# A change to a kernel

A Trainium2 kernel in raw Bass. Each change is traced through the code before it is run; then its result is given, and at the end why.

## The inputs

The reference program's inputs, by name, type and shape:

~~~text
x: float32 [64, 64, 128]
ctx_1024: float32 [64, 64, 128]
mask_SxS2_ik0: int32 [64, 64]
mask_Bx1x1xS2_if1: int32 [64, 1, 1, 64]
L0_xattn_sa_wq: float32 [128, 128]
L0_xattn_sa_bq: float32 [128]
L0_xattn_sa_wk: float32 [128, 128]
L0_xattn_sa_bk: float32 [128]
L0_xattn_sa_wv: float32 [128, 128]
L0_xattn_sa_bv: float32 [128]
L0_xattn_sa_wo: float32 [128, 128]
L0_xattn_sa_bo: float32 [128]
L0_xattn_ca_wq: float32 [128, 128]
L0_xattn_ca_bq: float32 [128]
L0_xattn_ca_wk: float32 [128, 128]
L0_xattn_ca_bk: float32 [128]
L0_xattn_ca_wv: float32 [128, 128]
L0_xattn_ca_bv: float32 [128]
L0_xattn_ca_wo: float32 [128, 128]
L0_xattn_ca_bo: float32 [128]
L0_xattn_ff_w1: float32 [128, 512]
L0_xattn_ff_b1: float32 [512]
L0_xattn_ff_w2: float32 [512, 128]
L0_xattn_ff_b2: float32 [128]
L0_xattn_g1: float32 [128]
L0_xattn_b1: float32 [128]
L0_xattn_g2: float32 [128]
L0_xattn_b2: float32 [128]
L0_xattn_g3: float32 [128]
L0_xattn_b3: float32 [128]
L0_ffn_ln1_g: float32 [128]
L0_ffn_ln1_b: float32 [128]
L0_ffn_ln2_g: float32 [128]
L0_ffn_ln2_b: float32 [128]
L0_ffn_mha_wq: float32 [2, 128, 16, 8]
L0_ffn_mha_bq: float32 [2, 16, 8]
L0_ffn_mha_wk: float32 [2, 128, 16, 8]
L0_ffn_mha_bk: float32 [2, 16, 8]
L0_ffn_mha_wv: float32 [2, 128, 16, 8]
L0_ffn_mha_bv: float32 [2, 16, 8]
L0_ffn_mha_wo: float32 [2, 16, 8, 128]
L0_ffn_mha_bo: float32 [2, 128]
L0_ffn_mha_rw: float32 [128, 2]
L0_ffn_mha_rb: float32 [2]
L0_ffn_ffn_rw: float32 [128, 8]
L0_ffn_ffn_rb: float32 [8]
L0_ffn_fw1: float32 [8, 128, 256]
L0_ffn_fw2: float32 [8, 256, 128]
~~~

## The kernel

This version passes the check below. Parts that the changes do not touch are left out, as marked.

~~~python
from contextlib import ExitStack
import concourse.bass as bass
from concourse import mybir
from concourse.alu_op_type import AluOpType as ALU
ACT = mybir.ActivationFunctionType
AX = mybir.AxisListType
F32 = mybir.dt.float32
BF16 = mybir.dt.bfloat16
I32 = mybir.dt.int32
P = 128
B, S, D = 64, 64, 128
H, DK = 16, 8
GB = 8
NS = 2
NIT = B // GB // NS
T = GB * S
NT = T // P
NPAIR = GB // 2
HALF = H // 2
NJJ = HALF // 2
VW = DK + 1
VB = H * VW
NFF = 512 // P
NE, NC = 8, 256 // P
NA = 4
MASKED = -(2.0 ** 30)
SCALE = float(DK) ** -0.5
ADD, SUB, MUL = ALU.add, ALU.subtract, ALU.mult
CORES = ((0, 0), (1, 0), (0, 1), (1, 1), (0, 2), (0, 3), (1, 2), (1, 3))
NP = NPAIR * len(CORES)
NSLOT = 3
POOL_CST = 8 + NS + 3 + 4 + 2 * 3 + 4 + 4 + 2 + 2
DVE_CST = 23
GAINS = (2, 2, 2, 0, 0, 0, 0)
HEAVY = ("stats", "norm", "v", "mix", "logits", "probs", "mean")
GENERAL = [f"G{i}" for i in range(7 - 2 * NSLOT)]
SLOT_BANKS = {f"X{i}": divmod(i, 2) for i in range(2 * NSLOT)}
BANKS = GENERAL + list(SLOT_BANKS)
COPIES = {"turn": 1, "q": 1, "k": 2, "v": 4, "wo": 1, "mix": NT, "h": 1, "fo": 1, "logits": 1, "eh": 1, "eo": NT}
OUTSIDE = (1, 2, 3)
EPS = (1e-5,) * 5 + (1e-6,) * 2
AFTER_GAP = (0, 4)
NFLUSH = 5
class Signal:
    def __init__(self, sem, per_step, before):
        self.sem, self.per, self.before = sem, per_step, before
    def at(self, it, n):
        return it * self.per + (self.before + n)
def experts(s, of):
    units = [("eh", s, (of[0], c)) for c in range(NC)]
    for e in of:
        if e + 1 in of:
            units += [("eh", s, (e + 1, c)) for c in range(NC)]
        units.append(("eo", s, e))
    return units + [("fin", s, 0)] * (NE - 1 in of)
def schedule(turns=range(7)):
    order, banks = [], [BANKS[i] for i in turns]
    waiting = {"T": [], "N": []}
    def norm(s, k):
        return [("stats", s, k), None, None, ("norm", s, k)] + [("gain", s, (k, i)) for i in range(GAINS[k])]
    def kv(s, a):
        return [("k", s, a), ("v", s, a)]
    def start(s):
        return norm(s, 0) + [("turn", s, 0), ("q", s, 0), ("turn", s, 1)] + kv(s, 0)
    def after_self(s):
        return [("wo", s, 0)] + norm(s, 1) + [("turn", s, 2), ("q", s, 1), ("spread", s, 1)]
    def after_cross(s):
        return ([("wo", s, 1)] + norm(s, 2) + [("turn", s, 3)] + [("h", s, c) for c in range(NFF)] + [None, ("fo", s, 0)]
                + norm(s, 3) + norm(s, 4) + norm(s, 5)
                + [("turn", s, 4), None, ("mean", s, 0), None, ("logits", s, 0), None, ("probs", s, 0)])
    def after_mixed(s):
        return ([("mix", s, 1)] + norm(s, 6)
                + [("turn", s, 5), None, ("mean", s, 1), None, ("logits", s, 1), None, ("probs", s, 1)])
    def place(unit):
        bank = None
        if unit[0] in COPIES:
            bank = banks.pop(0)
            banks.append(bank)
        order.append((*unit, bank))
    def side(todo, but=()):
        if todo and todo[0] and todo[0][0] in but:
            return
        unit = todo.pop(0) if todo else None
        if unit:
            place(unit)
            if todo and todo[0] and todo[0][0] == "gain" and unit[0] != "gain":
                place(todo.pop(0))
    def take(slots):
        banks[:] = GENERAL + [b for slot in slots for b, (own, _) in SLOT_BANKS.items() if own == slot]
    def gap(chain, filler, using=None):
        assert not any(waiting.values())
        if using is None:
            take(range(NSLOT))
        chain, filler = [u for u in chain if u], list(filler)
        total, n = len(filler), len(chain)
        while chain or filler:
            side(chain)
            while filler and (total - len(filler)) * n < (n - len(chain)) * total:
                side(filler)
    def period(new, todo, late):
        t, n = (waiting[u].pop() if waiting[u] else None for u in ("T", "N"))
        if t is not None:
            order.append(("T", None, t, None))
        if n is not None:
            order.append(("N", None, n, None))
        side(todo, ("logits",))
        if new is not None:
            order.append(("S", 0, new, None))
        side(todo)
        if n is not None:
            order.append(("O", None, n, None))
        todo[:0] = late
        if t is not None:
            order.append(("H", None, t, None))
        if new is not None:
            order.append(("S", 1, new, None))
            waiting["T"].append(new)
        side(todo, HEAVY)
        if t is not None:
            order.append(("W", None, t, None))
            waiting["N"].append(t)
        side(todo, HEAVY)
    def core(k, early, late=(), last=()):
        todo = list(early)
        for i in range(NPAIR):
            n = NPAIR * k + i
            take([(n + 1 + j) % NSLOT for j in range(NSLOT - 1 - i)] if k in AFTER_GAP else [])
            period(NPAIR * k + i, todo, list(late) if i == 1 else list(last) if i == NPAIR - 1 else [])
        return todo
    def flush(todo, late=()):
        n = waiting["T"][0]
        take([(n + 1 + j) % NSLOT for j in range(NSLOT - 1)])
        while any(waiting.values()):
            period(None, todo, late)
            late = ()
    def rest(todo):
        for unit in todo:
            if unit:
                place(unit)
    gap(start(0)[:-1], experts(1, range(3)), banks)
    one = experts(1, [3])
    rest(core(0, [("v", 0, 0)] + start(1)[:1] + one[:-1] + start(1)[1:3] + one[-1:] + start(1)[3:]))
    place(("late", 0, 0))
    rest(core(1, kv(0, 1), after_self(0)))
    rest(core(2, kv(1, 1), after_self(1)))
    a = core(3, [], after_cross(0))
    e = experts(1, range(4, NE))
    flush(a, e[:NFLUSH])
    e, b = e[NFLUSH:], after_cross(1)
    cut, ahead = a.index(("fo", 0, 0)) + 1, b.index(("fo", 1, 0))
    rows0 = [u for u in a[cut:a.index(("turn", 0, 4))] if u]
    b0, h1 = [u for u in b[:ahead] if u and u[0] != "h"], [u for u in b[:ahead] if u and u[0] == "h"]
    gap(a[:cut] + b0[:1] + rows0[:1] + b0[1:2] + rows0[1:2] + e[:2] + b0[2:-1] + e[2:3] + rows0[2:3] + e[3:5]
        + rows0[3:4] + e[5:6] + b0[-1:] + rows0[4:5] + h1[:2] + rows0[5:] + h1[2:]
        + [("turn", 0, 4), ("q", 0, 2), ("mean", 0, 0), ("k", 0, 2), ("fo", 1, 0), ("logits", 0, 0)] + e[6:]
        + [("probs", 0, 0)], [])
    place(("fetch", 0, 0))
    b = core(4, [None, None, ("q", 0, 3), ("k", 0, 3), ("v", 0, 2), ("v", 0, 3)] + b[ahead + 1:])
    rest(core(5, b + [("q", 1, 2)] + kv(1, 2), [("mix", 0, 0)]))
    a = core(6, [("q", 1, 3)] + kv(1, 3), after_mixed(0))
    e = experts(0, range(NE))
    e = core(7, a, [("mix", 1, 0)], e[:NFLUSH]) + e[NFLUSH:]
    flush(e)
    gap(after_mixed(1), e)
    return order, banks
class Banks:
    def __init__(self, order):
        self.of, self.filled, self.copied = {}, dict.fromkeys(BANKS, 0), dict.fromkeys(BANKS, 0)
        self.after = []
        for unit, s, arg, bank in order:
            if bank:
                self.of[unit, s, arg] = (bank, self.filled[bank], self.copied[bank])
                self.filled[bank] += 1
                self.copied[bank] += COPIES[unit]
            self.after.append(dict(self.copied))
        self.experts = [(s, arg) for unit, s, arg, _ in order if unit == "eo"]
def build(nc, x, ctx_in, mask_sa, mask_ca, w, out):
    _, left = schedule()
    order, _ = schedule([BANKS.index(b) for b in left])
    end = [(*unit, BANKS[i % len(BANKS)] if unit[0] in COPIES else None)
           for i, unit in enumerate(experts(1, range(NE)))]
    step_uses, end_uses = Banks(order), Banks(end)
    uses = step_uses
    with ExitStack() as stack:
        def sb(name, shape, dt=F32):
            return stack.enter_context(nc.sbuf_tensor(name, shape, dt))
        def sbs(name, shape, dt=F32, n=NS):
            return [sb(f"{name}_{i}", shape, dt) for i in range(n)]
        def sem(name, per_step):
            s = Signal(stack.enter_context(nc.semaphore(name)), per_step, int(per_step > 0))
            if per_step:
                primed.append(s.sem)
            return s
        def sems(name, per_step):
            return [sem(f"{name}_{i}", per_step) for i in range(NS)]
        primed = []
        ident = sb("ident", [P, P])
        ones = sb("ones", [P, P])
        eye_bf = sb("eye_bf", [S, 2, S], BF16)
        ones_row = sb("ones_row", [1, T], BF16)
        heads_eq = sb("heads_eq", [64, 16], BF16)
        spread = sb("spread", [64, 2, P], BF16)
        earlier = sb("earlier", [P, NE, NE])
        half_pow = sb("half_pow", [P, NT])
# ... lines 205 to 207 left out
        wv = sb("wv", [P, NA, D])
        wo = sb("wo", [P, NA, D])
        bq = sb("bq", [P, NA])
        bk = sb("bk", [P, 2, NA])
# ... lines 212 to 218 left out
        bcol = sb("bcol", [P, 4])
        grow = sb("grow", [P, 3, D])
        brow = sb("brow", [P, 3, D])
        w1 = sb("w1", [P, NFF, P])
# ... lines 223 to 242 left out
        hats = [[bufs[i] for i in (0, 1, 0, 1, 2, 0, 1)] for bufs in hat_bufs]
        st, mv, rs = sbs("st", [P, NT, 6]), sbs("mv", [P, NT, 2]), sbs("rs", [P, 2, NT])
# ... lines 245 to 267 left out
        psS = [stack.enter_context(nc.psum_tensor(f"psS{i}", [P, 1024], F32)) for i in range(NSLOT)]
        psG = {b: stack.enter_context(nc.psum_tensor(f"ps{b}", [P, 512], F32)) for b in GENERAL}
        psT = stack.enter_context(nc.psum_tensor("psT", [P, 512], F32))
# ... lines 271 to 279 left out
        stats, meanvar, hat = sems("stats", 7 * NT), sems("meanvar", 7 * NT), sems("hat", 7 * NT)
        pw = sems("pw", 4 * 2 + 3 * 3)
        PW = (0, 2, 5, 8, 11, 13, 15, 17)
# ... lines 283 to 287 left out
        QD = 16 * HALF
# ... lines 289 to 296 left out
        def full(it, key):
            bank, f, _ = uses.of[key]
            return filled[bank].sem, filled[bank].at(it, f + 1)
        def out_of(it, key, n=None):
            bank, _, c = uses.of[key]
            return copied[bank].sem, copied[bank].at(it, c + (COPIES[key[0]] if n is None else n))
        def latest(keys, but=()):
            by_bank = {uses.of[key][0]: key for key in keys}
            return [key for b, key in by_bank.items() if b not in but]
        def done(it, signal, n):
            return signal.sem, signal.at(it, max(n, 0))
        def spread_in(it, k):
            return done(it, qd_in[k % 2], QD * (k // 2 + 1))
        block = stack.enter_context(nc.Block())
        tiles = "(t p) d -> p t d"
        def rep(ap, n):
            return ap.rearrange("(a n) -> a n", a=1).broadcast_to([P, n])
        def col(ap):
            return ap.rearrange("(p a) -> p a", a=1)
        raw = pr[:, :, :, :].rearrange("p a b c -> p (a b) c").rearrange("p i (a n) -> p i a n", a=NA)
        perm_q, perm_o = tr[:, 0:D], tr[:, D:2 * D]
        early, late = [], []
# ... lines 319 to 347 left out
        N_CST, N_LATE = 16 * len(early), 16 * len(late)
# ... lines 349 to 353 left out
        def _(sp):
            nonlocal uses
            uses = step_uses
            def fetch(s, group):
                rows = bass.ts(group, T)
                sp.dma_start(xt[s][:, :, :], x_rows[rows, :].rearrange(tiles, p=P)).then_inc(x_in[s].sem, 16)
                sp.dma_start(ct[s][:, :, :], ctx_rows[rows, :].rearrange(tiles, p=P)).then_inc(ctx_ready[s].sem, 16)
            def fetch_mask(s, group):
                sp.dma_start(pm_int[:, :], pm_rows[:, bass.ts(group, T)].broadcast_to([P, T])).then_inc(pm_in[s].sem, 16)
# ... lines 363 to 371 left out
            def q(it, s, a):
                k = core_of[s, a]
                sp.wait_ge(*out_of(it, ("q", s, a)))
                sp.nop(nofuse=True)
                sp.wait_ge(*done(it, scored, 2 * NPAIR * (k - 1)))
                for j in range(HALF):
                    r = slice(2 * DK * j, 2 * DK * (j + 1))
                    c = slice(2 * P if a == 1 else 0, T)
                    sp.dma_start(qd[k % 2][r, j, c], qt[k % 2][r, c])\
                        .then_inc(qd_in[k % 2].sem, 16)
            def fin_(it, s, _):
                rows = bass.ts(NIT + it - 1 if s else it, T)
                sp.wait_ge(*done(it, fin_ready[s], 1))
                sp.nop(nofuse=True)
                sp.dma_start(out_rows[rows, :].rearrange(tiles, p=P), acc[s][:, :, :]).then_inc(stored[s].sem, 16)
# ... lines 387 to 409 left out
        NO_GROUP = [ft[1][5], acc[1], x1[1], wsel[1]]
        @block.gpsimd
        def _(pool):
# ... lines 413 to 452 left out
            pool.wait_ge(dve_cst.sem, 9)
            def stats_(it, s, k):
                if k in OUTSIDE:
                    pool.wait_ge(*done(it, meanvar[s], NT * (k + 1)))
                    pool.tensor_tensor(out=rs[s][:, 1, :], in0=mv[s][:, :, 1], in1=half_pow[:, :], op=ALU.pow)\
                        .then_inc(pw[s].sem, 1)
                else:
                    pool.wait_ge(*done(it, pw[s], PW[k] + 1))
                    pool.tensor_tensor(out=rs[s][:, 0, :], in0=rs[s][:, 1, :], in1=mhalf_pow[:, :], op=ALU.pow)\
                        .then_inc(pw[s].sem, 1)
            def gain(it, s, step):
                k, i = step
                row = (bo[:, 0, :], brow[:, 2, :]) if k == 0 else (grow[:, k - 1, :], (bo[:, 1, :], b2[:, :])[k - 1])
                dst = xt[s] if (k, i) == (0, 1) else resid[s]
                if i == 0 or k == 0:
                    pool.wait_ge(*done(it, hat[s], NT * (k + 1)))
                else:
                    pool.wait_ge(*done(it, residual[s], 2 * k + 1))
                pool.tensor_tensor(
                    out=dst[:, :, :], in0=hats[s][k][:, :, :] if i == 0 else dst[:, :, :],
                    in1=row[i].unsqueeze(1).broadcast_to([P, NT, D]), op=MUL if k and i == 0 else ADD)\
                    .then_inc(residual[s].sem, 1)
            def spread_(it, s, a):
                k, c = core_of[s, a], slice(P, 2 * P)
                pool.wait_ge(*out_of(it, ("q", s, a)))
                pool.wait_ge(*done(it, scored, 2 * NPAIR * (k - 1)))
                pool.tensor_tensor(out=qd[k % 2][:, :, c], in0=qt[k % 2][:, c].unsqueeze(1).broadcast_to([P, HALF, P]),
                                 in1=col_of[:, :].unsqueeze(2).broadcast_to([P, HALF, P]), op=MUL)\
                    .then_inc(qd_second.sem, 1)
            def T_(it, _, n):
                pool.wait_ge(*done(it, max_q, 2 * n + 2))
                pool.wait_ge(*done(it, shifted, n - 1))
                pool.tensor_tensor(
                    out=dd[:, n % 2, :].rearrange("p (c q) -> p c q", q=32),
                    in0=heads_eq[:, :].unsqueeze(2).broadcast_to([64, 16, 32]),
                    in1=m2[:, n % 2, :].unsqueeze(1).broadcast_to([64, 16, 32]), op=MUL).then_inc(max_d.sem, 1)
            def fin_(it, s, _):
                pool.wait_ge(*out_of(it, ("eo", s, NE - 1)))
                pool.tensor_tensor(out=acc[s][:, :, :], in0=acc[s][:, :, :], in1=x1[s][:, :, :], op=ADD)\
                    .then_inc(fin_ready[s].sem, 1)
            def late_(it, s, _):
                pool.wait_ge(late_in.sem, N_LATE)
            mine = {"late": late_, "stats": stats_, "gain": gain, "spread": spread_, "T": T_, "fin": fin_}
# ... lines 496 to 504 left out
        def _(act):
# ... lines 506 to 511 left out
            act.wait_ge(pe_cst.sem, 4)
            act.activation(wo[:, :, :].rearrange("p a n -> p (a n)"), psG[:, :], ACT.Copy).then_inc(act_cst.sem, 1)
            act.wait_ge(dve_cst.sem, DVE_CST)
            def bank(key):
                b = uses.of[key][0]
                return bank_of[b], copied[b].sem
            def turn(it, s, i):
                src, sem_ = bank(("turn", s, i))
                act.wait_ge(*full(it, ("turn", s, i)))
                if i < 2:
                    act.activation(ft[s][i][:, :], src, ACT.Copy).then_inc(sem_, 1)
                else:
                    act.activation(ft[s][i][:, :], src, ACT.Identity, bias=bcol[:, i - 2:i - 1],
                                   scale=gcol[:, i - 2:i - 1]).then_inc(sem_, 1)
            def q(it, s, a):
                if a == 0:
                    return
                k = core_of[s, a]
                src, sem_ = bank(("q", s, a))
                act.wait_ge(*full(it, ("q", s, a)))
                act.wait_ge(*spread_in(it, k - 2))
                act.activation(qt[k % 2][:, :], src, ACT.Identity, bias=bq[:, a:a + 1]).then_inc(sem_, 1)
            def k_(it, s, a):
                if a == 1:
                    return
                k = core_of[s, a]
                src, sem_ = bank(("k", s, a))
                act.wait_ge(*full(it, ("k", s, a)))
                act.wait_ge(*done(it, scored, 2 * NPAIR * (k - 1)))
                for gg in range(2):
                    act.activation(kst[k % 2][:, :, gg, :], src.rearrange("p (b k) -> p b k", k=S), ACT.Identity,
                                   bias=bk[:, gg, a:a + 1], scale=half_of[:, gg:gg + 1]).then_inc(sem_, 1)
            def H_(it, _, n):
                act.wait_ge(*done(it, shifted, n + 1))
                act.wait_ge(*done(it, pved, n - 1))
                act.activation(pr[:, n % 2, :, :].rearrange("p b c -> p (b c)"), psS[n % NSLOT][:, :], ACT.Exp,
                               scale=SCALE).then_inc(exped.sem, 1)
            def O_(it, _, n):
                k, i = divmod(n, NPAIR)
                act.wait_ge(*done(it, o_ps, n + 1))
                if k >= 2:
                    s, a = CORES[k - 2]
                    act.wait_ge(*full(it, ("mix", s, a - 2) if a > 1 else ("wo", s, a)))
                for jj in range(2):
                    act.activation(o2[k % 2][64 * jj:64 * jj + 64, 2 * i:2 * i + 2, :],
                                   psT[0:64, 0:256].rearrange("p (b j q) -> p b j q", b=2, j=2)[:, :, jj, :],
                                   ACT.Copy).then_inc(o_sb.sem, 1)
            def h(it, s, c):
                src, sem_ = bank(("h", s, c))
                act.wait_ge(*full(it, ("h", s, c)))
                for key in latest([("fo", 0, 0)] if s else [], (uses.of["h", s, c][0],)):
                    act.wait_ge(*full(it, key))
                act.activation(ht[:, c, :], src, ACT.Relu, bias=b1[:, c:c + 1]).then_inc(sem_, 1)
            def mean(it, s, k):
                act.wait_ge(*done(it, nsummed[s], k + 1))
                act.activation(nbc[s][:, :, :], nsum[s][:, :].unsqueeze(2).broadcast_to([P, GB, S]), ACT.Copy,
                               scale=1.0 / S).then_inc(nbcast[s].sem, 1)
            def logits(it, s, k):
                ne = (2, NE)[k]
                act.wait_ge(*done(it, rt[s], 5 * k + 2))
                act.activation(ex_l[s][:, :, 0:ne], lg[s][:, :, 0:ne], ACT.Exp).then_inc(rt_exp[s].sem, 1)
            def eh(it, s, ec):
# ... lines 574 to 584 left out
                act.activation(eht[:, e % 2, c, :], src, ACT.Gelu).then_inc(sem_, 1)
            def late_(it, s, _):
                act.wait_ge(late_in.sem, N_LATE)
            mine = {"late": late_, "turn": turn, "q": q, "k": k_, "H": H_, "O": O_, "h": h, "mean": mean, "logits": logits, "eh": eh}
# ... lines 589 to 597 left out
        def _(dve):
# ... lines 599 to 619 left out
            dve.wait_ge(dve_cst.sem, 10)
            dve.tensor_scalar(q_diag[:, :], ident[0:S, 0:S], q_open[:, 0:1], None, MUL).then_inc(dve_cst.sem, 1)
            dve.wait_ge(cst_in.sem, N_CST)
            for i, dst in enumerate((wq, wk)):
                for a in range(NA):
                    dve.tensor_copy(dst[:, a, :].rearrange("p (j g d) -> p g j d", g=2, d=DK),
                                    raw[:, i, a, :].rearrange("p (g j d) -> p g j d", g=2, d=DK))\
                        .then_inc(dve_cst.sem, 1)
            dve.wait_ge(pe_cst.sem, 1)
            dve.tensor_scalar(mask_t[:, :], psG[0:S, 0:S], 1.0, -MASKED, SUB, MUL).then_inc(dve_cst.sem, 1)
            dve.wait_ge(pe_cst.sem, 3)
            dve.tensor_copy(bq[:, :], psT[:, 0:NA]).then_inc(dve_cst.sem, 1)
            for gg in range(2):
                dve.tensor_scalar(bk[:, gg, :], psT[:, NA:2 * NA], half_of[:, gg:gg + 1], None, MUL)\
                    .then_inc(dve_cst.sem, 1)
            dve.wait_ge(act_cst.sem, 2)
            dve.wait_ge(dve_cst.sem, DVE_CST)
            def bank(key):
                b = uses.of[key][0]
                return bank_of[b], copied[b].sem
            def source(s, k):
                return (xt[s], res[s], res[s], res[s], x1[s], hats[s][4], acc[s])[k]
            def stats_(it, s, k):
                if k == 0:
                    dve.wait_ge(*done(it, x_in[s], 16))
                elif k < 3:
                    dve.wait_ge(*out_of(it, ("wo", s, k - 1)))
                elif k == 3:
                    dve.wait_ge(*out_of(it, ("fo", s, 0)))
                elif k == 4:
                    dve.wait_ge(*done(it, x1_steps[s], NT))
                elif k == 5:
                    dve.wait_ge(*done(it, hat[s], 5 * NT))
                else:
                    dve.wait_ge(*out_of(it, ("mix", s, 1)))
                for t in range(NT):
                    dve.bn_stats(st[s][:, t, :], source(s, k)[:, t, :]).then_inc(stats[s].sem, 1)
                dve.wait_ge(*done(it, stats[s], NT * (k + 1)))
                dve.nop(nofuse=True)
                for t in range(NT):
                    dve.bn_aggr(mv[s][:, t, :], st[s][:, t, :]).then_inc(meanvar[s].sem, 1)
                if k not in OUTSIDE:
                    dve.wait_ge(*done(it, meanvar[s], NT * (k + 1)))
                    dve.tensor_scalar(rs[s][:, 1, :], mv[s][:, :, 1], EPS[k], None, ADD).then_inc(pw[s].sem, 1)
            def norm_(it, s, k):
                if k == 3:
                    dve.wait_ge(*done(it, meanvar[s], NT * 4))
                    for t in range(NT):
                        dve.scalar_tensor_tensor(out=hats[s][3][:, t, :], in0=source(s, 3)[:, t, :],
                                                 scalar=mv[s][:, t, 0:1], in1=grow[:, 2, :], op0=SUB, op1=MUL)\
                            .then_inc(hat[s].sem, 1)
                if k in OUTSIDE:
                    dve.wait_ge(*done(it, pw[s], PW[k] + 1))
                    dve.tensor_scalar(rs[s][:, 1, :], rs[s][:, 1, :], EPS[k], None, ADD).then_inc(pw[s].sem, 1)
                    dve.wait_ge(*done(it, pw[s], PW[k] + 2))
                    dve.reciprocal(rs[s][:, 0, :], rs[s][:, 1, :]).then_inc(pw[s].sem, 1)
                dve.wait_ge(*done(it, pw[s], PW[k + 1]))
                if k == 3:
                    dve.wait_ge(*done(it, hat[s], NT * 4))
                    dve.wait_ge(*done(it, fin_ready[s], s))
                    for t in range(NT):
                        dve.scalar_tensor_tensor(out=x1[s][:, t, :], in0=hats[s][3][:, t, :],
                                                 scalar=rs[s][:, 0, t:t + 1], in1=xt[s][:, t, :], op0=MUL, op1=ADD)\
                            .then_inc(x1_steps[s].sem, 1)
                    return
                for t in range(NT):
                    dve.tensor_scalar(hats[s][k][:, t, :], source(s, k)[:, t, :], mv[s][:, t, 0:1],
                                      rs[s][:, 0, t:t + 1], SUB, MUL).then_inc(hat[s].sem, 1)
                if k == 0:
                    dve.wait_ge(*done(it, pm_in[s], 16))
                    for gg in range(2):
                        dve.tensor_scalar(pm[s][:, gg, :], pm_int[:, :], 0.0, half_of[:, gg:gg + 1], ALU.not_equal, MUL)\
                            .then_inc(pm_ready[s].sem, 1)
                    for gg in range(2):
                        dve.tensor_scalar(pm_bias[s][:, :, gg, :], pm_int[0:1, :].rearrange("p (b k) -> p b k", k=S),
                                          0.0, MASKED, ALU.is_equal, MUL).then_inc(pm_ready[s].sem, 1)
            def q(it, s, a):
                if a:
                    return
                k = core_of[s, 0]
                src, sem_ = bank(("q", s, 0))
                dve.wait_ge(*full(it, ("q", s, 0)))
                dve.wait_ge(*spread_in(it, k - 2))
                dve.scalar_tensor_tensor(out=qt[k % 2][:, :], in0=src, scalar=bq[:, 0:1], in1=q_any[:, :], op0=ADD,
                                         op1=MUL).then_inc(sem_, 1)
            def k_(it, s, a):
                if a != 1:
                    return
                k = core_of[s, 1]
                src, sem_ = bank(("k", s, 1))
                dve.wait_ge(*full(it, ("k", s, 1)))
                dve.wait_ge(*done(it, scored, 2 * NPAIR * (k - 1)))
                for gg in range(2):
                    dve.scalar_tensor_tensor(
                        out=kst[k % 2][:, :, gg, :], in0=src.rearrange("p (b k) -> p b k", k=S),
                        scalar=bk[:, gg, 1:2], in1=pm[s][:, gg, :].rearrange("p (b k) -> p b k", k=S), op0=ADD,
                        op1=MUL).then_inc(sem_, 1)
            def v(it, s, a):
                k = core_of[s, a]
                src_, sem_ = bank(("v", s, a))
                dve.wait_ge(*full(it, ("v", s, a)))
                dve.wait_ge(*done(it, pved, NPAIR * (k - 2)))
                for c in range(2):
                    for gg in range(2):
# ... lines 724 to 726 left out
                        dve.tensor_tensor(out=vb[k % 3][64 * gg:64 * gg + 64, c:GB:2, gg, :, 0:DK],
                                          in0=src[:, :, gg, :, :],
                                          in1=bias.unsqueeze(1).broadcast_to([64, NT, HALF, DK]), op=ADD)\
                            .then_inc(sem_, 1)
            def S_(it, c, n):
                dve.wait_ge(*done(it, scored, 2 * n + c + 1))
                if c == 0:
                    dve.wait_ge(*done(it, maxed, n))
                dve.transpose(tr[:, 512 * c:512 * c + 512], psS[n % NSLOT][:, 512 * c:512 * c + 512])\
                    .then_inc(turned.sem, 1)
                if c == 1:
                    dve.wait_ge(*done(it, turned, 2 * n + 2))
                    dve.wait_ge(*done(it, max_t, n - 1))
                    dve.tensor_reduce(rmax[:, n % 2, :], tr[:, :].rearrange("p (c k) -> p c k", k=32), axis=AX.X,
                                      op=ALU.max).then_inc(maxed.sem, 1)
            def spread_(it, s, a):
                k, c = core_of[s, a], slice(0, P)
                dve.wait_ge(*out_of(it, ("q", s, a)))
                dve.wait_ge(*done(it, scored, 2 * NPAIR * (k - 1)))
                dve.tensor_tensor(out=qd[k % 2][:, :, c], in0=qt[k % 2][:, c].unsqueeze(1).broadcast_to([P, HALF, P]),
                                 in1=col_of[:, :].unsqueeze(2).broadcast_to([P, HALF, P]), op=MUL)\
                    .then_inc(qd_first.sem, 1)
            def T_(it, _, n):
                dve.wait_ge(*done(it, max_t, n + 1))
                dve.wait_ge(*done(it, max_d, n - 1))
                for gg in range(2):
                    src = psT[0:32, 256 + 64 * gg:320 + 64 * gg].rearrange("p (k q) -> p q k", k=2)
                    dve.tensor_reduce(m2[32 * gg:32 * gg + 32, n % 2, :], src, axis=AX.X, op=ALU.max)\
                        .then_inc(max_q.sem, 1)
            def N_(it, _, n):
                o = psS[n % NSLOT][:, 0:2 * VB].rearrange("p (c j v) -> p c j v", j=2, v=VW)
                dve.wait_ge(*done(it, pved, n + 1))
                dve.reciprocal(rd[:, n % 2, :], o[:, :, :, DK]).then_inc(inverted.sem, 1)
                dve.wait_ge(*done(it, inverted, n + 1))
                dve.wait_ge(*done(it, o_ps, n - 1))
                for jj in range(2):
                    r = slice(64 * jj, 64 * jj + 64)
                    dve.tensor_tensor(
                        out=on[r, n % 2, :, :].rearrange("p b (c d) -> p (b c) d", d=DK), in0=o[r, :, jj, 0:DK],
                        in1=rd[r, n % 2, :].rearrange("p (c j) -> p c j", j=2)[:, :, jj].unsqueeze(2)
                        .broadcast_to([64, 16, DK]), op=MUL).then_inc(normed.sem, 1)
            def wo_(it, s, a):
                src, sem_ = bank(("wo", s, a))
                dve.wait_ge(*full(it, ("wo", s, a)))
                dve.wait_ge(*done(it, residual[s], (1, 4)[a]))
                dve.tensor_tensor(out=res[s][:, :, :], in0=src.rearrange("p (t d) -> p t d", d=D),
                                  in1=resid[s][:, :, :], op=ADD).then_inc(sem_, 1)
            def fo(it, s, _):
                src, sem_ = bank(("fo", s, 0))
                dve.wait_ge(*full(it, ("fo", s, 0)))
                dve.wait_ge(*done(it, residual[s], 6))
                dve.tensor_tensor(out=res[s][:, :, :], in0=src.rearrange("p (t d) -> p t d", d=D),
                                  in1=resid[s][:, :, :], op=ADD).then_inc(sem_, 1)
            def mix(it, s, m):
                src, sem_ = bank(("mix", s, m))
                dve.wait_ge(*full(it, ("mix", s, m)))
                if m:
                    dve.wait_ge(*out_of(it, ("mix", s, 0)))
                else:
                    dve.wait_ge(*done(it, acc_init[s], 2 * NT))
                for t in range(NT):
                    dve.scalar_tensor_tensor(out=acc[s][:, t, :], in0=src[:, P * t:P * t + P],
                                             scalar=p1[s][:, t, m:m + 1], in1=acc[s][:, t, :], op0=MUL, op1=ADD)\
                        .then_inc(sem_, 1)
            def mean(it, s, k):
                dve.wait_ge(*out_of(it, ("turn", s, 4 + k)))
                dve.tensor_reduce(nsum[s][:, :], ft[s][4 + k][:, :].rearrange("p (b s) -> p b s", s=S), axis=AX.X,
                                  op=ADD).then_inc(nsummed[s].sem, 1)
            def logits(it, s, k):
                ne, rb, n = (2, NE)[k], (rb1, rb2)[k], 5 * k
                src, sem_ = bank(("logits", s, k))
                l, m = lg[s][:, :, 0:ne], lm[s][:, :]
                dve.wait_ge(*full(it, ("logits", s, k)))
                dve.tensor_tensor(out=l, in0=src[:, 0:NT * ne].rearrange("p (t e) -> p t e", e=ne),
                                  in1=rb[:, :].unsqueeze(1).broadcast_to([P, NT, ne]), op=ADD).then_inc(sem_, 1)
                dve.wait_ge(*out_of(it, ("logits", s, k)))
                dve.tensor_reduce(m, l, axis=AX.X, op=ALU.max).then_inc(rt[s].sem, 1)
                dve.wait_ge(*done(it, rt[s], n + 1))
                dve.tensor_tensor(out=l, in0=l, in1=m.unsqueeze(2).broadcast_to([P, NT, ne]), op=SUB)\
                    .then_inc(rt[s].sem, 1)
            def probs(it, s, k):
                ne, n, p = (2, NE)[k], 5 * k, (p1, p2)[k][s][:, :, :]
                l, m, ex = lg[s][:, :, :], lm[s][:, :], ex_l[s][:, :, 0:ne]
# ... lines 810 to 813 left out
                dve.wait_ge(*done(it, rt[s], n + 4))
                dve.tensor_tensor(out=p, in0=ex, in1=m.unsqueeze(2).broadcast_to([P, NT, ne]), op=MUL)\
                    .then_inc(rt[s].sem, 1)
                dve.wait_ge(*done(it, rt[s], n + 5))
                if k == 0:
                    dve.wait_ge(*done(it, stored[s], 16 * s))
                    for mm in range(2):
                        if mm:
                            dve.wait_ge(*done(it, acc_init[s], NT))
                        for t in range(NT):
                            dve.scalar_tensor_tensor(
                                out=acc[s][:, t, :], in0=bo[:, 2 + mm, :], scalar=p1[s][:, t, mm:mm + 1],
                                in1=acc[s][:, t, :] if mm else hats[s][4][:, t, :], op0=MUL, op1=ADD)\
                                .then_inc(acc_init[s].sem, 1)
                    return
                n, ws = n + 5, wsel[s][:, :, :]
                by_e, by_other = (p.unsqueeze(u).broadcast_to([P, NT, NE, NE]) for u in (3, 2))
                dve.tensor_tensor(out=beats[:, :, :, :], in0=by_other, in1=by_e, op=ALU.is_gt).then_inc(rt[s].sem, 1)
                dve.tensor_tensor(out=ties[:, :, :, :], in0=by_other, in1=by_e, op=ALU.is_equal)\
                    .then_inc(rt[s].sem, 1)
                dve.wait_ge(*done(it, rt[s], n + 2))
                dve.tensor_tensor(out=ties[:, :, :, :], in0=ties[:, :, :, :],
                                  in1=earlier[:, :, :].unsqueeze(1).broadcast_to([P, NT, NE, NE]), op=MUL)\
                    .then_inc(rt[s].sem, 1)
                dve.wait_ge(*done(it, rt[s], n + 3))
                dve.tensor_tensor(out=beats[:, :, :, :], in0=beats[:, :, :, :], in1=ties[:, :, :, :], op=ADD)\
                    .then_inc(rt[s].sem, 1)
                dve.wait_ge(*done(it, rt[s], n + 4))
                dve.tensor_reduce(l, beats[:, :, :, :], axis=AX.X, op=ADD).then_inc(rt[s].sem, 1)
                dve.wait_ge(*done(it, rt[s], n + 5))
                dve.scalar_tensor_tensor(out=ws, in0=l, scalar=2.0, in1=p, op0=ALU.is_lt, op1=MUL)\
                    .then_inc(rt[s].sem, 1)
                dve.wait_ge(*done(it, rt[s], n + 6))
                dve.tensor_reduce(m, ws, axis=AX.X, op=ADD).then_inc(rt[s].sem, 1)
                dve.wait_ge(*done(it, rt[s], n + 7))
                dve.reciprocal(m, m).then_inc(rt[s].sem, 1)
                dve.wait_ge(*done(it, rt[s], n + 8))
                dve.tensor_tensor(out=ws, in0=ws, in1=m.unsqueeze(2).broadcast_to([P, NT, NE]), op=MUL)\
                    .then_inc(rt[s].sem, 1)
                dve.wait_ge(*done(it, rt[s], n + 9))
            def eo(it, s, e):
                src, sem_ = bank(("eo", s, e))
                dve.wait_ge(*full(it, ("eo", s, e)))
                if e:
                    dve.wait_ge(*out_of(it, ("eo", s, e - 1)))
                for t in range(NT):
                    dve.scalar_tensor_tensor(out=acc[s][:, t, :], in0=src[:, P * t:P * t + P],
                                             scalar=wsel[s][:, t, e:e + 1], in1=acc[s][:, t, :], op0=MUL, op1=ADD)\
                        .then_inc(sem_, 1)
            def late_(it, s, _):
                dve.wait_ge(late_in.sem, N_LATE)
            mine = {"late": late_, "stats": stats_, "norm": norm_, "spread": spread_, "q": q, "k": k_, "v": v, "S": S_, "T": T_, "N": N_, "wo": wo_,
                    "fo": fo, "mix": mix, "mean": mean, "logits": logits, "probs": probs, "eo": eo}
            with dve.Fori(0, NIT) as it:
                for unit, s, arg, _ in order:
                    if unit in mine:
                        mine[unit](it, s, arg)
            uses = end_uses
            for unit, s, arg, _ in end:
                if unit in mine:
                    mine[unit](NIT, s, arg)
        @block.tensor
        def _(pe):
            nonlocal uses
            uses = step_uses
            pe.wait_ge(dve_cst.sem, 11)
            pe.wait_ge(pool_cst.sem, POOL_CST)
            pe.transpose(psG[0:S, 0:S], m_open[:, :], ident[0:S, 0:S]).then_inc(pe_cst.sem, 1)
            pe.matmul(psT[:, 0:S], ones[0:S, :], q_diag[:, :], start=True, stop=True).then_inc(pe_cst.sem, 1)
            pe.wait_ge(cst_in.sem, N_CST)
            pe.wait_ge(act_cst.sem, 1)
            pe.matmul(psT[:, 0:2 * NA], perm_q, b_in[:, :, :].rearrange("p i a -> p (i a)"), start=True, stop=True)\
                .then_inc(pe_cst.sem, 1)
            pe.wait_ge(dve_cst.sem, 20)
            pe.matmul(psG[:, :], perm_o, raw[:, 2, :, :].rearrange("p a n -> p (a n)"), start=True, stop=True)\
                .then_inc(pe_cst.sem, 1)
            pe.wait_ge(act_cst.sem, 2)
            pe.wait_ge(dve_cst.sem, DVE_CST)
            pairs = [0]
            def bank(it, key, *inputs):
                b, _, c = uses.of[key]
                pe.wait_ge(*done(it, copied[b], c))
                for other in latest(inputs, (b,)):
                    pe.wait_ge(*out_of(it, other))
                if b in SLOT_BANKS:
                    n = pairs[0] - 1 - (pairs[0] - 1 - SLOT_BANKS[b][0]) % NSLOT
                    pe.wait_ge(*done(it, normed, 2 * (n + 1)))
                return bank_of[b], filled[b].sem
            def turn(it, s, i):
                src = (hats[s][0], ct[s], hats[s][1], hats[s][2], hats[s][5], hats[s][6])[i]
                dst, sem_ = bank(it, ("turn", s, i))
                if i == 1:
                    pe.wait_ge(*done(it, ctx_ready[s], 16))
                else:
                    pe.wait_ge(*done(it, hat[s], NT * (1, 0, 2, 3, 6, 7)[i]))
                for t in range(NT):
                    last = pe.transpose(dst[:, P * t:P * t + P], src[:, t, :], ident[:, :])
                last.then_inc(sem_, 1)
            def q(it, s, a):
                i = (0, 2, 4, 4)[a]
                dst, sem_ = bank(it, ("q", s, a), ("turn", s, i))
                pe.matmul(dst, wq[:, a, :], ft[s][i][:, :], start=True, stop=True).then_inc(sem_, 1)
            def k_(it, s, a):
                i = (0, 1, 4, 4)[a]
                dst, sem_ = bank(it, ("k", s, a), ("turn", s, i))
                pe.matmul(dst, wk[:, a, :], ft[s][i][:, :], start=True, stop=True).then_inc(sem_, 1)
            def v(it, s, a):
                i = (0, 1, 4, 4)[a]
                dst, sem_ = bank(it, ("v", s, a), ("turn", s, i))
                for t in range(NT):
                    last = pe.matmul(dst[:, P * t:P * t + P], ft[s][i][:, P * t:P * t + P], wv[:, a, :],
                                     start=True, stop=True)
                last.then_inc(sem_, 1)
            def S_(it, c, n, at):
                k, i = divmod(n, NPAIR)
                s, a = CORES[k]
                pairs[0] = n + 1
                if c == 0:
# ... lines 932 to 942 left out
                    for b in shared:
                        pe.wait_ge(*done(it, copied[b], at.get(b, 0)))
                    pe.wait_ge(*done(it, normed, 2 * (n - NSLOT + 1)))
                b = 2 * i + c
# ... lines 947 to 952 left out
                if a == 1:
                    last = pe.matmul(dst, pm_bias[s][:, b, :, :].rearrange("p g k -> p (g k)"), ones_row[:, :],
                                     start=False, stop=True)
                last.then_inc(scored.sem, 1)
            def T_(it, _, n, outputs):
                pe.wait_ge(*done(it, maxed, n + 1))
                pe.wait_ge(*done(it, o_sb, 2 * outputs))
                pe.wait_ge(*done(it, max_q, 2 * n))
                pe.transpose(psT[0:32, 256:384], rmax[:, n % 2, :], ident[:, :]).then_inc(max_t.sem, 1)
            def H_(it, _, n):
                pe.wait_ge(*done(it, max_d, n + 1))
                for c in range(2):
                    last = pe.matmul(psS[n % NSLOT][:, 512 * c:512 * c + 512], spread[:, c, :], dd[:, n % 2, :],
                                     start=False, stop=True, skip_group_check=True)
                last.then_inc(shifted.sem, 1)
            def W_(it, _, n):
                k, i = divmod(n, NPAIR)
# ... lines 970 to 973 left out
                for c in range(2):
                    for t in range(NJJ):
                        last = pe.matmul(psS[n % NSLOT][:, VB * c + 36 * t:VB * c + 36 * t + 36],
                                         pr[:, n % 2, c, P * t:P * t + P],
                                         vb[k % 3][:, 2 * i + c, :, 2 * t:2 * t + 2, :]
                                         .rearrange("p g j v -> p g (j v)"), start=True, stop=True)
                last.then_inc(pved.sem, 1)
            def O_(it, _, n, maxima):
                pe.wait_ge(*done(it, normed, 2 * n + 2))
                pe.wait_ge(*done(it, max_q, 2 * maxima))
                pe.wait_ge(*done(it, o_sb, 2 * n))
                pe.nop(nofuse=True)
                for c in range(2):
                    last = pe.transpose(psT[0:64, P * c:P * c + P], on[:, n % 2, c, :], ident[:, :])
                last.then_inc(o_ps.sem, 1)
            def project(it, key, a):
                s = key[1]
                k = core_of[s, a]
                dst, sem_ = bank(it, key)
                pe.wait_ge(*done(it, o_sb, 2 * NPAIR * (k + 1)))
                for t in range(NT):
                    last = pe.matmul(dst[:, P * t:P * t + P], o2[k % 2][:, 2 * t:2 * t + 2, :]
                                     .rearrange("p b q -> p (b q)"), wo[:, a, :], start=True, stop=True)
                last.then_inc(sem_, 1)
            def wo_(it, s, a):
                project(it, ("wo", s, a), a)
            def mix(it, s, m):
                project(it, ("mix", s, m), 2 + m)
            def h(it, s, c):
                dst, sem_ = bank(it, ("h", s, c), ("turn", s, 3))
                pe.matmul(dst, w1[:, c, :], ft[s][3][:, :], start=True, stop=True).then_inc(sem_, 1)
            def fo(it, s, _):
                dst, sem_ = bank(it, ("fo", s, 0), *(("h", s, c) for c in range(NFF)))
                for t in range(NT):
                    for c in range(NFF):
                        last = pe.matmul(dst[:, P * t:P * t + P], ht[:, c, P * t:P * t + P], w2[:, c, :],
                                         start=c == 0, stop=c == NFF - 1)
                last.then_inc(sem_, 1)
            def logits(it, s, k):
                ne, rw = (2, NE)[k], (rw1, rw2)[k]
                dst, sem_ = bank(it, ("logits", s, k))
                pe.wait_ge(*done(it, nbcast[s], k + 1))
                for t in range(NT):
                    last = pe.matmul(dst[:, ne * t:ne * t + ne], nbc[s][:, 2 * t:2 * t + 2, :]
                                     .rearrange("p b s -> p (b s)"), rw[:, :], start=True, stop=True)
                last.then_inc(sem_, 1)
            def eh(it, s, ec):
                e, c = ec
                key = ("eh", s, ec)
                dst, sem_ = bank(it, key) if s else bank(it, key, ("turn", s, 5))
                if s:
                    pe.wait_ge(*done(it, nsummed[s], 0))
                pe.matmul(dst, e1[:, e, c, :], ft[s][5][:, :], start=True, stop=True).then_inc(sem_, 1)
            def eo(it, s, e):
                dst, sem_ = bank(it, ("eo", s, e), *(("eh", s, (e, c)) for c in range(NC)))
                for t in range(NT):
                    for c in range(NC):
                        last = pe.matmul(dst[:, P * t:P * t + P], eht[:, e % 2, c, P * t:P * t + P], e2[:, e, c, :],
                                         start=c == 0, stop=c == NC - 1)
                last.then_inc(sem_, 1)
            def late_(it, s, _):
                pe.wait_ge(late_in.sem, N_LATE)
            mine = {"late": late_, "turn": turn, "q": q, "k": k_, "v": v, "H": H_, "W": W_, "wo": wo_, "mix": mix,
# ... lines 1037 to 1054 left out
def kernel(**inputs):
# ... lines 1056 to 1060 left out
    for name, value in inputs.items():
        a = np.ascontiguousarray(value)
        arrays[f"in_{name}"] = a
        ap[name] = nc.dram_tensor(f"in_{name}", a.shape, mybir.dt.from_np(a.dtype), kind="ExternalInput").ap()
    out = nc.dram_tensor("out_0", (B, S, D), F32, kind="ExternalOutput").ap()
# ... lines 1066 to 1082 left out
~~~

## The check

Each version is built for the chip and then run in the instruction-level simulator with its race detector on. The run must end, and the outputs must be finite and agree with the reference within bounds. A version can fail by a data race, a semaphore race, a deadlock, NaN or inf, wrong values, a read of memory that it has not written, or a refusal by the build. The simulator fills memory that was never written with NaN and refuses most reads of bytes that still belong to an earlier tile.

## Change 1, to the kernel above

~~~diff
--- before.py
+++ after.py
@@ -32,7 +32,7 @@
 POOL_CST = 8 + NS + 3 + 4 + 2 * 3 + 4 + 4 + 2 + 2
 DVE_CST = 23
 GAINS = (2, 2, 2, 0, 0, 0, 0)
-HEAVY = ("stats", "norm", "v", "mix", "logits", "probs", "mean")
+HEAVY = ("stats", "shift", "norm", "v", "mix", "logits", "probs", "mean")
 GENERAL = [f"G{i}" for i in range(7 - 2 * NSLOT)]
 SLOT_BANKS = {f"X{i}": divmod(i, 2) for i in range(2 * NSLOT)}
 BANKS = GENERAL + list(SLOT_BANKS)
@@ -57,7 +57,7 @@
     order, banks = [], [BANKS[i] for i in turns]
     waiting = {"T": [], "N": []}
     def norm(s, k):
-        return [("stats", s, k), None, None, ("norm", s, k)] + [("gain", s, (k, i)) for i in range(GAINS[k])]
+        return [("stats", s, k), ("shift", s, 3) if k == 3 else None, None, ("norm", s, k)] + [("gain", s, (k, i)) for i in range(GAINS[k])]
     def kv(s, a):
         return [("k", s, a), ("v", s, a)]
     def start(s):
@@ -125,7 +125,9 @@
         for i in range(NPAIR):
             n = NPAIR * k + i
             take([(n + 1 + j) % NSLOT for j in range(NSLOT - 1 - i)] if k in AFTER_GAP else [])
-            period(NPAIR * k + i, todo, list(late) if i == 1 else list(last) if i == NPAIR - 1 else [])
+            if i == NPAIR - 2:
+                todo += last
+            period(NPAIR * k + i, todo, list(late) if i == 1 else [])
         return todo
     def flush(todo, late=()):
         n = waiting["T"][0]
@@ -150,13 +152,14 @@
     cut, ahead = a.index(("fo", 0, 0)) + 1, b.index(("fo", 1, 0))
     rows0 = [u for u in a[cut:a.index(("turn", 0, 4))] if u]
     b0, h1 = [u for u in b[:ahead] if u and u[0] != "h"], [u for u in b[:ahead] if u and u[0] == "h"]
-    gap(a[:cut] + b0[:1] + rows0[:1] + b0[1:2] + rows0[1:2] + e[:2] + b0[2:-1] + e[2:3] + rows0[2:3] + e[3:5]
-        + rows0[3:4] + e[5:6] + b0[-1:] + rows0[4:5] + h1[:2] + rows0[5:] + h1[2:]
+    gap(a[:cut] + b0[:1] + rows0[:2] + b0[1:2] + rows0[2:3] + e[:2] + b0[2:-1] + e[2:3] + rows0[3:4] + e[3:5]
+        + rows0[4:5] + e[5:6] + b0[-1:] + rows0[5:6] + h1[:2] + rows0[6:] + h1[2:]
         + [("turn", 0, 4), ("q", 0, 2), ("mean", 0, 0), ("k", 0, 2), ("fo", 1, 0), ("logits", 0, 0)] + e[6:]
         + [("probs", 0, 0)], [])
     place(("fetch", 0, 0))
     b = core(4, [None, None, ("q", 0, 3), ("k", 0, 3), ("v", 0, 2), ("v", 0, 3)] + b[ahead + 1:])
-    rest(core(5, b + [("q", 1, 2)] + kv(1, 2), [("mix", 0, 0)]))
+    at = b.index(("turn", 1, 4)) + 1 if ("turn", 1, 4) in b else 0
+    rest(core(5, b[:at] + [("q", 1, 2)] + b[at:at + 2] + kv(1, 2) + b[at + 2:], [("mix", 0, 0)]))
     a = core(6, [("q", 1, 3)] + kv(1, 3), after_mixed(0))
     e = experts(0, range(NE))
     e = core(7, a, [("mix", 1, 0)], e[:NFLUSH]) + e[NFLUSH:]
@@ -661,13 +664,13 @@
                 if k not in OUTSIDE:
                     dve.wait_ge(*done(it, meanvar[s], NT * (k + 1)))
                     dve.tensor_scalar(rs[s][:, 1, :], mv[s][:, :, 1], EPS[k], None, ADD).then_inc(pw[s].sem, 1)
+            def shift(it, s, _):
+                dve.wait_ge(*done(it, meanvar[s], NT * 4))
+                for t in range(NT):
+                    dve.scalar_tensor_tensor(out=hats[s][3][:, t, :], in0=source(s, 3)[:, t, :],
+                                             scalar=mv[s][:, t, 0:1], in1=grow[:, 2, :], op0=SUB, op1=MUL)\
+                        .then_inc(hat[s].sem, 1)
             def norm_(it, s, k):
-                if k == 3:
-                    dve.wait_ge(*done(it, meanvar[s], NT * 4))
-                    for t in range(NT):
-                        dve.scalar_tensor_tensor(out=hats[s][3][:, t, :], in0=source(s, 3)[:, t, :],
-                                                 scalar=mv[s][:, t, 0:1], in1=grow[:, 2, :], op0=SUB, op1=MUL)\
-                            .then_inc(hat[s].sem, 1)
                 if k in OUTSIDE:
                     dve.wait_ge(*done(it, pw[s], PW[k] + 1))
                     dve.tensor_scalar(rs[s][:, 1, :], rs[s][:, 1, :], EPS[k], None, ADD).then_inc(pw[s].sem, 1)
@@ -862,7 +865,7 @@
                         .then_inc(sem_, 1)
             def late_(it, s, _):
                 dve.wait_ge(late_in.sem, N_LATE)
-            mine = {"late": late_, "stats": stats_, "norm": norm_, "spread": spread_, "q": q, "k": k_, "v": v, "S": S_, "T": T_, "N": N_, "wo": wo_,
+            mine = {"late": late_, "stats": stats_, "shift": shift, "norm": norm_, "spread": spread_, "q": q, "k": k_, "v": v, "S": S_, "T": T_, "N": N_, "wo": wo_,
                     "fo": fo, "mix": mix, "mean": mean, "logits": logits, "probs": probs, "eo": eo}
             with dve.Fori(0, NIT) as it:
                 for unit, s, arg, _ in order:
~~~

### Trace

1. Hunks in order.
 - `HEAVY` gains `"shift"`, which affects only `side(todo, HEAVY)`.
 - `norm(s, 3)` becomes `stats, shift, None, norm`, still four entries.
 - `core` now appends `last` to `todo` before period 2. Before, `last` went to the front of `todo` inside period 3.
 - The `rows0` slices in the long `gap` are renumbered.
 - Core 5's list moves `("q",1,2)` and `kv(1,2)` up, between `turn`, `mean`, `logits` and `probs`. This touches bank G0, `qt[0]`, `qd[0]`, `kst[0]` and `vb[0]`.
 - On the vector engine the first block of `norm_` becomes `shift`. It touches `hats[s][3]`, `mv`, `res` and `hat`.
 - `mine` gains `shift`.

2. `HEAVY`, `norm` and core 4. Core 4's `todo` is two `None`, q, k, v, v, then `b[ahead + 1:]`.
 - Period 0 pops None, None, q, k. Period 1 pops v, v, and both HEAVY calls stop at `stats`.
 - Period 2 pops `stats(1,3)`, `shift(1,3)`, None, then stops at `norm`. Period 3 pops `norm(1,3)`, `stats(1,4)`, None, None.
 - Left over: norm4, stats5, None, None, norm5, turn4, None, mean, None, logits, None, probs. The old list leaves the same remainder.
 - For s=1, then, only `shift` moves: from period 3 to period 2.

3. Slices. `rows0` drops `None` and now has seven units: stats3, shift3, norm3, stats4, norm4, stats5, norm5. `rows0[:2]`, `[2:3]`, `[3:4]`, `[4:5]`, `[5:6]`, `[6:]` use each once, in order. `b0` starts with wo(1,1), stats(1,2), norm(1,2). The result is wo(1,1), stats(0,3), shift(0,3), stats(1,2), norm(0,3): nothing dropped or doubled, and shift before norm.

4. Does `shift` overwrite `hats[s][3]` while an older reader is active? The index list `(0, 1, 0, 1, 2, 0, 1)` puts k=1 and k=3 in one buffer. The k=1 readers are turn(s,2) on the tensor engine and `gain` (1,0) on the Pool engine.
 - `fo` on the vector engine waits `full(it, ("fo", s, 0))`. The PE issues fo after turn(s,2), and the Trainium skill's TensorE page says matmuls complete in program order.
 - `fo` also waits `residual[s], 6`, which covers the Pool gains.
 - stats3 waits `out_of(it, ("fo", s, 0))`, and `shift` waits `meanvar` at `NT * 4`. Both readers are finished by then. Where `hat_bufs` is built is left out; the index list alone is used here.

5. Do the waits that left `norm_` still cover its reads? `shift` keeps `done(it, meanvar[s], NT * 4)` before reading `mv`. `norm_` for k=3 keeps `done(it, hat[s], NT * 4)` before reading `hats[s][3]`. With NT=4, `hat` goes from 12 to 16 within the step, and norm4 raises it to 20 only afterwards. The next writer of `mv`, stats4, follows norm3, whose `hat` wait proves that shift has finished reading `mv`. Pool's pow only reads `mv[s][:, :, 1]`, so there is no conflict. `rs` comes from pow on Pool and then the reciprocal, guarded by `pw`.

6. Can the earlier `hat` increments satisfy somebody else's wait? turn(s,3) and gain k=2 wait at 12. Both precede fo by the chain of step 4, and shift comes after fo. The wait at 20 in stats5 needs norm4. No waiter sees a mixed count.

7. Core 5. `b` has turn(1,4) at index 5, so `at` is 6, and `todo` is norm4, stats5, None, None, norm5, turn4, q, None, mean, k, v, None, logits, None, probs.
 - Period 0: norm4, stats5, None, None. Period 1: norm5, turn4; then mix(0,0) goes to the front and stops both HEAVY calls.
 - Period 2: mix(0,0), q, None, stop at mean. Period 3: mean, k, stop at v. `rest` places v, logits, probs.
 - mix(0,0) keeps its slot. It needs O of pair 19, which runs in period 21, core 5's period 1. That holds.

8. Is q(1,2) too early for its buffers? k=6, so `qt[0]` and `qd[0]`.
 - ScalarE waits `spread_in(it, 4)`, so core 4's copies out of `qt[0]` have landed.
 - SP waits `out_of` the q, then `scored` at `2 * NPAIR * 5` = 40, meaning the scores of pairs 16 to 19 have been taken and `qd[0]` is free. Core 5 reads `qd[1]`.
 - Core 6 starts with pair 24, after these units. In core 5 `take([])` leaves only G0, so turn4, mix(0,0), q, k, v and logits all use it. Each PE `bank` call waits on `copied` at the running count, which includes turn4's copy, so the `ft[1][4]` read is ordered even though `latest` drops the same bank.

9. k and v. k waits `scored` 40 before writing `kst[0]`, last used by core 4. v waits `pved` at `NPAIR * 4` = 16. `vb[0]` was last read by core 3, pairs 12 to 15, so that is exact. The waited pairs precede these units in every queue, so there is no cycle. mean(1,0) keeps its slot, and logits still follows mean.

10. Core 7, where `last` moved. Core 6 still leaves mean, None, logits, None, probs for s=0.
 - Core 7's period 0 places mean and pops None. Period 1 refuses logits at the first call, places it at the second, then puts mix(1,0) in front.
 - Before period 2, e[:5] is appended: eh(0,0), eh(0,1), eh(1,0), eh(1,1), eo(0). Period 2 places mix(1,0), pops None, stops at probs.
 - Period 3 places probs, then eh(0,0), eh(0,1), eh(1,0). The old list placed two. The remainder plus `e[NFLUSH:]` keeps expert order, so probs(0,1) still precedes every eo and `wsel` is written first.

11. Could these earlier eh units deadlock? eh(0,0) now lies between S0 and O of period 31 in every engine's order. On the PE it needs turn(0,5), placed in core 6, and G0's copies, the last by mix(1,0) on the vector engine in period 30. Its ScalarE copy needs only the fill. eh(1,0) waits for ScalarE's eh(0,1), preceded there by H(30), whose PE part is earlier too. eht slots 0 and 1 differ. The slot-reuse wait lies in lines left out, but it concerns an unchanged expert order.

12. Flush: pair 31 is in slot 1, and `take` offers slots 2 and 0. For slot 0 the PE waits `normed` at 62, that is N(30), placed first in the flush period and needing W(30), already issued. Bank counts come from `Banks(order)` and follow the new order; the second `schedule` call continues from `left`.

13. Weighing. Each moved unit keeps its own semaphore waits, and those waits name work earlier in the common order. The riskiest new access is the earlier q(1,2) writing `qt[0]` and `qd[0]`, closed by `spread_in(it, k - 2)` and by `scored` at 40. The second is `shift` writing the k=1 buffer, closed by the `meanvar` wait behind fo. The residual risk is in left-out lines, chiefly the eh copy and the S waits. The forecast is a pass.

Verdict before the run: it passes the check (chance of passing: 90 in 100).

### Result

The version passed the check.

## Why change 1 passed

A near version read memory that it had not written, or went out of bounds:

~~~text
RuntimeError: Attempt to read data for sbuf tensor wsel_0 (id: 101) accessed memory that's uninitialized
~~~

From that version to this one:

~~~diff
--- before.py
+++ after.py
@@ -126,5 +126,7 @@
             n = NPAIR * k + i
             take([(n + 1 + j) % NSLOT for j in range(NSLOT - 1 - i)] if k in AFTER_GAP else [])
-            period(NPAIR * k + i, todo, list(late) if i == 1 else list(last) if i == NPAIR - 2 else [])
+            if i == NPAIR - 2:
+                todo += last
+            period(NPAIR * k + i, todo, list(late) if i == 1 else [])
         return todo
     def flush(todo, late=()):
~~~

The change could most easily have broken in core 7, where `last`, the list `e[:NFLUSH]`, meets a `todo` that still holds `probs` for (0, 1). Only that unit writes `wsel[0]`; `eo` reads it through `scalar=wsel[s][:, t, e:e + 1]`. No semaphore ties `eo` to `probs`: both sit on the vector engine, so their place in `order` decides.

At the start of period 2, `todo` is mix(1,0), None, probs. `todo += last` puts the experts behind probs. Period 2 places mix, pops None and stops at probs, which is in `HEAVY`. Period 3 places probs, then eh(0,0), eh(0,1), eh(1,0). The first `eo` comes later, and the last wait in `probs`, `done(it, rt[s], n + 9)`, covers the final `ws` write.

The near version passed `last` to `period` at `i == NPAIR - 2`, where `todo[:0] = late` puts it in front. Period 2 then places eh(0,0) and eh(0,1) past the blocked probs, and period 3 places eh(1,0), eh(1,1) and eo(0) before it. In iteration 0 `wsel[0]` is unwritten, which matches the message naming `wsel_0`. The starting kernel also inserted in front, but in period 3, after probs had been placed. The rule comes from the code; the message confirms the read.

On a chip. No chip run of this version is shown, and a pass in the simulator leaves that open.

The trace in hindsight. The forecast was right. Step 10 decided it: it ran core 7 period by period and found that "probs(0,1) still precedes every eo and `wsel` is written first", exactly what the near version lost. Recounted, one detail is off: step 12 says that N(30) is placed first in the flush period, but `period` appends T(31) before it. Both stand ahead of every side unit there, so the conclusion holds. Steps 4 to 6 close the new `shift` unit with the `meanvar` and `hat` waits, and steps 7 to 9 close the earlier q, k and v of core 5. Step 4 noted that the building of `hat_bufs` is left out; step 11 left the slot-reuse wait of `eh` to left-out lines. The pass settles both doubts for the simulated runs only.

To carry over. When a change moves where a batch of units joins a static schedule, check whether it joins at the front or the back of the pending list, and whether a producer that the batch relies on by program order alone is still pending there.
